# A change to a kernel

A Trainium2 kernel in raw Bass. Each change is traced through the code before it is run; then its result is given, and at the end why.

## The inputs

From the reference program:

~~~python
kernel_name = 'mk_xattn_seq_d2_seqx_r8_fb2a8a'
~~~

The reference program's inputs, by name, type and shape:

~~~text
x: float32 [128, 64, 128]
ctx_1024: float32 [128, 64, 128]
mask_BxS2_ik0: int32 [128, 64]
L0_xattn_Wq: float32 [128, 128]
L0_xattn_bq: float32 [128]
L0_xattn_Wk: float32 [128, 128]
L0_xattn_bk: float32 [128]
L0_xattn_Wv: float32 [128, 128]
L0_xattn_bv: float32 [128]
L0_xattn_gamma: float32 [128]
L0_xattn_beta: float32 [128]
L1_xattn_sa_wq: float32 [128, 128]
L1_xattn_sa_bq: float32 [128]
L1_xattn_sa_wk: float32 [128, 128]
L1_xattn_sa_bk: float32 [128]
L1_xattn_sa_wv: float32 [128, 128]
L1_xattn_sa_bv: float32 [128]
L1_xattn_sa_wo: float32 [128, 128]
L1_xattn_sa_bo: float32 [128]
L1_xattn_ca_wq: float32 [128, 128]
L1_xattn_ca_bq: float32 [128]
L1_xattn_ca_wk: float32 [128, 128]
L1_xattn_ca_bk: float32 [128]
L1_xattn_ca_wv: float32 [128, 128]
L1_xattn_ca_bv: float32 [128]
L1_xattn_ca_wo: float32 [128, 128]
L1_xattn_ca_bo: float32 [128]
L1_xattn_ff_w1: float32 [128, 512]
L1_xattn_ff_b1: float32 [512]
L1_xattn_ff_w2: float32 [512, 128]
L1_xattn_ff_b2: float32 [128]
L1_xattn_ln1_g: float32 [128]
L1_xattn_ln1_b: float32 [128]
L1_xattn_ln2_g: float32 [128]
L1_xattn_ln2_b: float32 [128]
L1_xattn_ln3_g: float32 [128]
L1_xattn_ln3_b: float32 [128]
~~~

## The kernel

This version passes the check below. Parts that the changes do not touch are left out, as marked.

~~~python
from contextlib import ExitStack
import numpy as np
import concourse.bass as bass
from concourse import mybir
F32 = mybir.dt.float32
ALU = mybir.AluOpType
ACT = mybir.ActivationFunctionType
AX = mybir.AxisListType
B, S, D, H, FF = 128, 64, 128, 16, 512
DH = D // H
P = 128
TILES = B * S // P
LAYERS = 3
G = LAYERS * TILES
HALF = H // 2
PAIRS = HALF // 2
VC = 2 * DH
EPS = 1e-5
SCALE = float(1.0 / np.sqrt(np.float32(DH)))
SLOTS = 4
FCH = FF // P
GROUP = 4
GROUPS = TILES // GROUP
SELF, CROSS = 1, 2
# ... lines 25 to 31 left out
    def value(self, k=0):
        return self.n + k if self.r is None else self.r * self.stride + (self.n + k)
    def rounds(self, k=0):
        n = (self.n - k) // self.stride
        return 16 * n if self.r is None else self.r * 16 + 16 * n
    @property
    def layer(self):
        return self.n // TILES
# ... lines 40 to 45 left out
def due(count):
    return not isinstance(count, int) or count >= 1
def walk_tiles(eng, step, before, after):
    for n in range(-before, 2 * SLOTS):
        step(At(n, SLOTS))
    for layer in range(LAYERS):
        first, last = layer * TILES + 2 * SLOTS, (layer + 1) * TILES - 2 * SLOTS
        with eng.Fori(0, (last - first) // SLOTS) as r:
            for k in range(SLOTS):
                step(At(first + k, SLOTS, r))
        end = G + after if layer == LAYERS - 1 else (layer + 1) * TILES + 2 * SLOTS
        for n in range(last, end):
            step(At(n, SLOTS))
def walk_groups(eng, step, before, after):
    for n in range(-before, 4):
        step(At(n, 2))
    with eng.Fori(0, (GROUPS - 8) // 2) as r:
        for k in range(2):
            step(At(4 + k, 2, r))
    for n in range(GROUPS - 4, GROUPS + after):
        step(At(n, 2))
def exists(g):
    return 0 <= g.n < G
def group_exists(j):
    return 0 <= j.n < GROUPS
def build(nc, a, out, mid):
    ctx = ExitStack()
    with ctx:
        def sb(name, shape, dt=F32):
            return ctx.enter_context(nc.sbuf_tensor(name, shape, dt))
        def bank(name):
            return ctx.enter_context(nc.psum_tensor(name, [P, 512], F32))
        def sem(name):
            return ctx.enter_context(nc.semaphore(name))
        ident = sb("ident", [P, P])
        head_mask = sb("head_mask", [P, H])
        neg_half = sb("neg_half", [P, GROUP])
        w_q = sb("w_q", [P, LAYERS, D])
        w_k = sb("w_k", [P, LAYERS, D])
        w_v = sb("w_v", [P, LAYERS, D])
        w_o = sb("w_o", [P, LAYERS, D])
        b_q = sb("b_q", [P, LAYERS])
        b_k = sb("b_k", [P, LAYERS])
        b_v = sb("b_v", [P, LAYERS, H // 2, DH])
        b_o = sb("b_o", [P, LAYERS, D])
        ln_g = sb("ln_g", [P, LAYERS + 1, D])
        ln_b = sb("ln_b", [P, LAYERS + 1, D])
        w_1 = sb("w_1", [P, FF])
        b_1 = sb("b_1", [P, FCH])
        w_2 = sb("w_2", [P, FCH, D])
        b_2 = sb("b_2", [P, D])
        mask_i = sb("mask_i", [P, TILES], mybir.dt.int32)
# ... lines 98 to 101 left out
        x_res = sb("x_res", [P, SLOTS, D])
        xcT = sb("xcT", [P, SLOTS, 2, P])
        QT = sb("QT", [P, SLOTS, P])
        KT = sb("KT", [P, SLOTS, P])
        Kx = sb("Kx", [P, 2, 2, H, S])
        v_sum = sb("v_sum", [P, 2, H // 2, DH])
        Vx = sb("Vx", [P, SLOTS, 2, H // 2, 2, VC])
        row_max = sb("row_max", [P, 2, H])
        shifted = sb("shifted", [P, 2, 2, HALF, S])
        probs = sb("probs", [P, 2, 2, HALF * S])
        PT = sb("PT", [P, 2, 2, PAIRS, P])
        OT = sb("OT", [P, 2, 2, P])
        inv_sum = sb("inv_sum", [P, 2, H])
        attn = sb("attn", [P, 2, H, DH])
        attnT = sb("attnT", [P, 2, P])
        y_x = sb("y_x", [P, D])
        z = sb("z", [P, SLOTS, D])
        stats = sb("stats", [P, 6])
        mean_var = sb("mean_var", [P, SLOTS, 2])
# ... lines 121 to 138 left out
        proj_bank = bank("proj_bank")
        score_bank = [bank("score_bank0"), bank("score_bank1")]
        pt_bank = [bank("pt_bank0"), bank("pt_bank1")]
        ot_bank = bank("ot_bank")
        tail_bank = bank("tail_bank")
        loaded = sem("loaded")
        consts_zero = sem("consts_zero")
        consts_band = sem("consts_band")
        consts_set = sem("consts_set")
        mask_cast = sem("mask_cast")
        mask_set = sem("mask_set")
        v_zeroed = sem("v_zeroed")
        v_ones = sem("v_ones")
        x_loaded = [sem(f"x_loaded{s}") for s in range(SLOTS)]
        c_loaded = [sem(f"c_loaded{s}") for s in range(SLOTS)]
        res_loaded = [sem(f"res_loaded{s}") for s in range(SLOTS)]
# ... lines 155 to 157 left out
        projected = sem("projected")
        k_ready = sem("k_ready")
        q_ready = sem("q_ready")
        v_added = sem("v_added")
        v_ready = sem("v_ready")
        k_spread = sem("k_spread")
        scored = [sem("scored0"), sem("scored1")]
# ... lines 165 to 169 left out
        pv_done = sem("pv_done")
# ... lines 171 to 175 left out
        attn_copied = sem("attn_copied")
        y_done = sem("y_done")
        tail_free = sem("tail_free")
        z_ready = sem("z_ready")
        stats_ready = sem("stats_ready")
        mean_ready = sem("mean_ready")
        var_ready = sem("var_ready")
# ... lines 183 to 212 left out
        def column(v, n):
            return v.rearrange("(c p) -> p c", p=n)
        def row(v):
            return v.rearrange("(a n) -> a n", a=1).to_broadcast([P, v.shape[0]])
        L1 = "L1_xattn_"
        kinds = ["L0_xattn_W", L1 + "sa_w", L1 + "ca_w"]
        biases = ["L0_xattn_b", L1 + "sa_b", L1 + "ca_b"]
        loads = []
        for n in range(LAYERS):
            loads += [(w_q[:, n, :], a[kinds[n] + "q"]), (w_k[:, n, :], a[kinds[n] + "k"]),
                      (w_v[:, n, :], a[kinds[n] + "v"]),
                      (b_q[:, n:n + 1], column(a[biases[n] + "q"], P)),
                      (b_k[:, n:n + 1], column(a[biases[n] + "k"], P))]
            for e in range(2):
                of_heads = a[biases[n] + "v"].rearrange("(c e d) -> e c d", e=2, d=DH)[e:e + 1, :, :]
                loads.append((b_v[e * S:(e + 1) * S, n, :, :], of_heads.to_broadcast([S, H // 2, DH])))
            if n:
                loads += [(w_o[:, n, :], a[kinds[n] + "o"]), (b_o[:, n, :], row(a[biases[n] + "o"]))]
        for n, (g, b) in enumerate([("L0_xattn_gamma", "L0_xattn_beta")] +
                                   [(L1 + f"ln{i}_g", L1 + f"ln{i}_b") for i in (1, 2, 3)]):
            loads += [(ln_g[:, n, :], row(a[g])), (ln_b[:, n, :], row(a[b]))]
        loads += [(w_1[:, :], a[L1 + "ff_w1"]), (b_1[:, :], column(a[L1 + "ff_b1"], P)),
                  (w_2[:, :, :], a[L1 + "ff_w2"].rearrange("(c p) n -> p c n", p=P)),
                  (b_2[:, :], row(a[L1 + "ff_b2"])),
                  (mask_i[:, :], a["mask_BxS2_ik0"].rearrange("(t b) s -> (b s) t", b=P // S))]
        LOADED = 16 * len(loads)
        @block.sync
        def _(sp):
            def weights_loaded(g):
                if g.r is not None:
                    sp.wait_ge(loaded, LOADED)
            def load_inputs(g):
                weights_loaded(g)
                if due(g.value(1 - SLOTS)):
                    sp.wait_ge(in_transposed, g.value(1 - SLOTS))
                src, tile = x_t if g.layer == 0 else mid_t[g.layer - 1], g.value(-g.layer * TILES)
                sp.dma_start(x_in[:, g.slot, :], tile_of(src, tile)).then_inc(x_loaded[g.slot], 16)
                if g.layer != SELF:
                    sp.dma_start(c_in[:, g.slot, :], tile_of(c_t, tile)).then_inc(c_loaded[g.slot], 16)
            def load_residual(g):
                weights_loaded(g)
                if due(g.value(1 - SLOTS)):
                    sp.wait_ge(z_ready, g.value(1 - SLOTS))
                src, tile = x_t if g.layer == 0 else mid_t[g.layer - 1], g.value(-g.layer * TILES)
                sp.dma_start(x_res[:, g.slot, :], tile_of(src, tile)).then_inc(res_loaded[g.slot], 16)
# ... lines 258 to 262 left out
            def step(i):
                if exists(i + 6):
                    load_inputs(i + 6)
                if exists(i):
                    load_residual(i)
                if exists(i - 3):
                    store(i - 3)
            with nc.allow_non_contiguous_dma(reason="biases and the mask, once"):
                for dst, src in loads:
                    sp.dma_start(dst, src).then_inc(loaded, 16)
            walk_tiles(sp, step, 6, 3)
            def load_group(j):
                weights_loaded(j)
                if due(j.value(-1)):
                    sp.wait_ge(f_z_ready, j.value(-1))
                sp.dma_start(f_in[:, j.par, :, :], group_of(mid_t[2], j.value())).then_inc(f_loaded[j.par], 16)
            def store_group(j):
# ... lines 280 to 293 left out
        def _(pe):
            def transpose_inputs(g):
                pe.wait_ge(x_loaded[g.slot], g.rounds(-SLOTS))
                if g.layer != SELF:
                    pe.wait_ge(c_loaded[g.slot], g.rounds(-SLOTS + (TILES if g.layer == CROSS else 0)))
                if due(g.value()):
                    pe.wait_ge(in_copied, g.value())
                last = nc.tensor.transpose(in_bank[:, 0:P], x_in[:, g.slot, :], ident[:, :])
                if g.layer != SELF:
                    last = nc.tensor.transpose(in_bank[:, P:2 * P], c_in[:, g.slot, :], ident[:, :])
                last.then_inc(in_transposed, 1)
            def project(g):
                kv = 0 if g.layer == SELF else 1
                pe.wait_ge(in_copied, g.value(1))
                if due(g.value()):
                    pe.wait_ge(v_ready, g.value())
                q_src, kv_src = xcT[:, g.slot, 0, :], xcT[:, g.slot, kv, :]
                nc.tensor.matmul(proj_bank[:, P:2 * P], w_k[:, g.layer, :], kv_src, start=True, stop=True)
                nc.tensor.matmul(proj_bank[:, 0:P], w_q[:, g.layer, :], q_src, start=True, stop=True)
                for b in range(2):
                    for e in range(2):
                        heads = w_v[:, g.layer, :].rearrange("p (c e d) -> p e c d", e=2, d=DH)[:, e, :, :]
                        last = nc.tensor.matmul(proj_bank[e * S:(e + 1) * S, 2 * P + b * S:2 * P + (b + 1) * S],
                                                kv_src[:, b * S:(b + 1) * S], heads, start=True, stop=True)
                last.then_inc(projected, 1)
            def score(g, h):
                pe.wait_ge(q_ready, g.value(1))
                pe.wait_ge(k_spread, g.value(1))
                if due(g.value()):
                    pe.wait_ge(shift_ready[h], g.value())
                for b in range(2):
                    last = nc.tensor.matmul(score_bank[h][b * S:(b + 1) * S, :],
                                            QT[:, g.slot, b * S:(b + 1) * S],
                                            Kx[:, g.par, b, h * HALF:(h + 1) * HALF, :],
                                            start=True, stop=True)
                last.then_inc(scored[h], 1)
            def transpose_probs(g, h):
                pe.wait_ge(exp_ready[h], g.value(1))
                if due(g.value()):
                    pe.wait_ge(pt_copied[h], g.value())
                for c in range(PAIRS):
                    last = nc.tensor.transpose(pt_bank[h][:, c * P:(c + 1) * P],
                                               probs[:, g.par, h, c * P:(c + 1) * P], ident[:, :])
                last.then_inc(probs_transposed[h], 1)
            def weigh_values(g, h):
                pe.wait_ge(pt_copied[h], g.value(1))
                if h == 0:
                    pe.wait_ge(v_ready, g.value(1))
                    if due(g.value()):
                        pe.wait_ge(ot_copied, g.value())
                for b in range(2):
                    for c in range(PAIRS):
                        last = nc.tensor.matmul(
                            ot_bank[32 * c:32 * c + 32, h * P + b * S:h * P + (b + 1) * S],
                            Vx[:, g.slot, b, h * PAIRS + c, :, :],
                            PT[:, g.par, h, c, b * S:(b + 1) * S], start=True, stop=True)
                if h == 1:
                    last.then_inc(pv_done, 1)
            def transpose_back(g):
                pe.wait_ge(ot_copied, g.value(1))
                if due(g.value()):
                    pe.wait_ge(tail_free, g.value())
                for h in range(2):
                    last = nc.tensor.transpose(tail_bank[:, h * P:(h + 1) * P], OT[:, g.par, h, :],
                                               ident[:, :])
                last.then_inc(o_back, 1)
            def transpose_attn(g):
                pe.wait_ge(attn_ready, g.value(1 - TILES))
                nc.tensor.transpose(tail_bank[:, 2 * P:3 * P], attn[:, g.par, :, :], ident[:, :])\
                    .then_inc(attn_transposed, 1)
            def project_out(g):
                pe.wait_ge(attn_copied, g.value(1 - TILES))
                nc.tensor.matmul(tail_bank[:, 3 * P:4 * P], attnT[:, g.par, :], w_o[:, g.layer, :],
                                 start=True, stop=True).then_inc(y_done, 1)
            def step(i):
                if exists(i):
                    transpose_probs(i, 0)
                if exists(i - 1):
                    transpose_back(i - 1)
                if exists(i):
                    transpose_probs(i, 1)
                if exists(i + 1):
                    score(i + 1, 0)
                if exists(i + 3):
                    project(i + 3)
                if exists(i - 1) and (i - 1).layer:
                    transpose_attn(i - 1)
                if exists(i):
                    weigh_values(i, 0)
                if exists(i + 1):
                    score(i + 1, 1)
                if exists(i - 1) and (i - 1).layer:
                    project_out(i - 1)
                if exists(i):
                    weigh_values(i, 1)
                if exists(i + 4):
                    transpose_inputs(i + 4)
            pe.wait_ge(consts_set, 2)
            pe.wait_ge(loaded, LOADED)
            walk_tiles(pe, step, 4, 1)
            hid_bank = score_bank + pt_bank
# ... lines 395 to 421 left out
            def group_step(j):
# ... lines 423 to 426 left out
                if group_exists(j):
                    down(j)
            pe.wait_ge(norm_ready, G)
            walk_groups(pe, group_step, 1, 0)
        @block.scalar
        def _(act):
            def copy_inputs(g):
                n = 1 if g.layer == SELF else 2
                act.wait_ge(in_transposed, g.value(1))
                if due(g.value(1 - SLOTS)):
                    act.wait_ge(projected, g.value(1 - SLOTS))
                nc.scalar.activation(xcT[:, g.slot, 0:n, :].rearrange("p n t -> p (n t)"),
                                     in_bank[:, 0:n * P], ACT.Copy).then_inc(in_copied, 1)
            def exponentials(g, h):
                if g.layer == 0:
                    act.wait_ge(mask_set, 1)
                act.wait_ge(shift_ready[h], g.value(1))
                if due(g.value(-1)):
                    act.wait_ge(probs_transposed[h], g.value(-1))
                if g.layer:
                    scale = SCALE
                elif g.r is None:
                    scale = row_scale[:, g.n:g.n + 1]
                else:
                    scale = row_scale[:, bass.ds(g.value(), 1)]
                nc.scalar.activation(probs[:, g.par, h, :],
                                     shifted[:, g.par, h, :, :].rearrange("p h k -> p (h k)"),
                                     ACT.Exp, scale=scale).then_inc(exp_ready[h], 1)
            def copy_pt(g, h):
                act.wait_ge(probs_transposed[h], g.value(1))
                if due(g.value(-1)):
                    act.wait_ge(pv_done, g.value(-1))
                nc.scalar.activation(PT[:, g.par, h, :, :].rearrange("p c q -> p (c q)"),
                                     pt_bank[h][:, :], ACT.Copy).then_inc(pt_copied[h], 1)
            def copy_ot(g):
                act.wait_ge(pv_done, g.value(1))
                if due(g.value(-1)):
                    act.wait_ge(o_back, g.value(-1))
                nc.scalar.activation(OT[:, g.par, :, :].rearrange("p h q -> p (h q)"),
                                     ot_bank[:, 0:2 * P], ACT.Copy).then_inc(ot_copied, 1)
# ... lines 467 to 472 left out
            def step(i):
                if exists(i):
                    copy_pt(i, 0)
                    copy_pt(i, 1)
                if exists(i - 1) and (i - 1).layer:
                    copy_attn(i - 1)
                if exists(i + 1):
                    exponentials(i + 1, 0)
                if exists(i + 4):
                    copy_inputs(i + 4)
                if exists(i):
                    copy_ot(i)
                if exists(i + 1):
                    exponentials(i + 1, 1)
            walk_tiles(act, step, 4, 1)
            hid_bank = score_bank + pt_bank
            def group_step(j):
# ... lines 490 to 502 left out
            walk_groups(act, group_step, 1, 0)
        @block.vector
        def _(dve):
            def take_projections(g):
                dve.wait_ge(projected, g.value(1))
                if due(g.value(1 - SLOTS)):
                    dve.wait_ge(k_spread, g.value(1 - SLOTS))
                first = g.layer == 0
                nc.vector.tensor_scalar(KT[:, g.slot, :], proj_bank[:, P:2 * P],
                                        b_k[:, g.layer:g.layer + 1], 0.0 if first else None,
                                        ALU.add, ALU.max if first else ALU.bypass).then_inc(k_ready, 1)
                if due(g.value(1 - SLOTS)):
                    dve.wait_ge(scored[1], g.value(1 - SLOTS))
                nc.vector.tensor_scalar(QT[:, g.slot, :], proj_bank[:, 0:P],
                                        b_q[:, g.layer:g.layer + 1], 0.0 if first else None,
                                        ALU.add, ALU.max if first else ALU.bypass).then_inc(q_ready, 1)
                if due(g.value(1 - SLOTS)):
                    dve.wait_ge(pv_done, g.value(1 - SLOTS))
                v_psum = proj_bank[:, 2 * P:3 * P].rearrange("p (b c d) -> p b c d", b=2, d=DH)
                if first:
                    bias = b_v[:, 0, :, :].unsqueeze(1).to_broadcast([P, 2, H // 2, DH])
                    if due(g.value()):
                        dve.wait_ge(v_ready, g.value())
                    nc.vector.tensor_tensor(v_sum[:, :, :, :], v_psum, bias, ALU.add).then_inc(v_added, 1)
                    dve.wait_ge(v_added, g.value(1))
                for e in range(2):
                    rows = slice(e * S, (e + 1) * S)
                    dst = Vx[rows, g.slot, :, :, e, 0:DH]
                    if first:
                        last = nc.vector.tensor_scalar(dst, v_sum[rows, :, :, :], 0.0, None, ALU.max)
                    else:
                        bias = b_v[rows, g.layer, :, :].unsqueeze(1).to_broadcast([S, 2, H // 2, DH])
                        last = nc.vector.tensor_tensor(dst, v_psum[rows, :, :, :], bias, ALU.add)
                last.then_inc(v_ready, 1)
            def maxima(g, h):
                dve.wait_ge(scored[h], g.value(1))
                nc.vector.tensor_reduce(row_max[:, g.par, h * HALF:(h + 1) * HALF],
                                        score_bank[h][:, :].rearrange("p (h k) -> p h k", k=S),
                                        AX.X, ALU.max).then_inc(max_ready[h], 1)
            def shift(g, h):
                dve.wait_ge(max_ready[h], g.value(1))
                if due(g.value(-1)):
                    dve.wait_ge(exp_ready[h], g.value(-1))
                top = row_max[:, g.par, h * HALF:(h + 1) * HALF].unsqueeze(2).to_broadcast([P, HALF, S])
                nc.vector.tensor_tensor(shifted[:, g.par, h, :, :],
                                        score_bank[h][:, :].rearrange("p (h k) -> p h k", k=S),
                                        top, ALU.subtract).then_inc(shift_ready[h], 1)
# ... lines 550 to 554 left out
            def normalise(g):
                dve.wait_ge(inv_ready, g.value(1))
                inv = inv_sum[:, g.par, :].unsqueeze(2).to_broadcast([P, H, DH])
                if g.layer:
                    if due(g.value(-1 - TILES)):
                        dve.wait_ge(attn_transposed, g.value(-1 - TILES))
                nc.vector.tensor_tensor(attn[:, g.par, :, :], tail_view()[:, :, 0:DH], inv, ALU.mult)\
                    .then_inc(attn_ready if g.layer else tail_free, 1)
            def residual(g):
                dve.wait_ge(res_loaded[g.slot], g.rounds(-SLOTS))
                if due(g.value(1 - SLOTS)):
                    dve.wait_ge(norm_ready, g.value(1 - SLOTS))
                if g.layer == 0:
                    dve.wait_ge(tail_free, g.value(1))
                    nc.vector.tensor_tensor(z[:, g.slot, :], attn[:, g.par, :, :].rearrange("p h d -> p (h d)"),
                                            x_res[:, g.slot, :], ALU.add).then_inc(z_ready, 1)
                else:
                    dve.wait_ge(y_done, g.value(1 - TILES))
                    nc.vector.tensor_tensor(y_x[:, :], tail_bank[:, 3 * P:4 * P], x_res[:, g.slot, :],
                                            ALU.add).then_inc(tail_free, 1)
                    dve.wait_ge(tail_free, g.value(1))
                    nc.vector.tensor_tensor(z[:, g.slot, :], y_x[:, :], b_o[:, g.layer, :],
                                            ALU.add).then_inc(z_ready, 1)
            def moments(g):
                dve.wait_ge(z_ready, g.value(1))
                nc.vector.bn_stats(stats[:, :], z[:, g.slot, :]).then_inc(stats_ready, 1)
                dve.wait_ge(v_ones, 2)
                dve.wait_ge(stats_ready, g.value(1))
                nc.vector.bn_aggr(mean_var[:, g.slot, :], stats[:, :]).then_inc(mean_ready, 1)
                dve.wait_ge(mean_ready, g.value(1))
                nc.vector.tensor_scalar(var_eps[:, g.slot:g.slot + 1], mean_var[:, g.slot, 1:2], EPS, None,
                                        ALU.add).then_inc(var_ready, 1)
# ... lines 587 to 591 left out
                                        rstd[:, g.slot:g.slot + 1], ALU.subtract, ALU.mult)\
                    .then_inc(norm_ready, 1)
            def step(i):
                if exists(i - 1):
                    invert(i - 1)
                if exists(i - 2):
                    layer_norm(i - 2)
                if exists(i - 1):
                    normalise(i - 1)
                if exists(i + 1):
                    maxima(i + 1, 0)
                if exists(i + 3):
                    take_projections(i + 3)
                if exists(i + 1):
                    shift(i + 1, 0)
                if exists(i + 1):
                    maxima(i + 1, 1)
                if exists(i - 1):
                    residual(i - 1)
                if exists(i + 1):
                    shift(i + 1, 1)
                if exists(i - 1):
                    moments(i - 1)
            nc.vector.memset(Vx[:, :, :, :, :, :].rearrange("p s b c e v -> p (s b c e v)"), 0.0)\
                .then_inc(v_zeroed, 1)
            dve.wait_ge(v_zeroed, 1)
            for e in range(2):
                nc.vector.memset(Vx[e * S:(e + 1) * S, :, :, :, e, DH:DH + 1]
                                 .rearrange("p s b c v -> p (s b c v)"), 1.0).then_inc(v_ones, 1)
            dve.wait_ge(loaded, LOADED)
            nc.vector.tensor_copy(mask_f[:, :], mask_i[:, :]).then_inc(mask_cast, 1)
            dve.wait_ge(mask_cast, 1)
            nc.vector.tensor_scalar(row_scale[:, :], mask_f[:, :], 0.0, SCALE, ALU.not_equal, ALU.mult)\
# ... lines 625 to 676 left out
        def _(pool):
            def spread_keys(g):
                pool.wait_ge(k_ready, g.value(1))
                if due(g.value(-1)):
                    pool.wait_ge(scored[1], g.value(-1))
                for b in range(2):
                    keys = KT[:, g.slot, b * S:(b + 1) * S].unsqueeze(1).to_broadcast([P, H, S])
                    only = head_mask[:, :].unsqueeze(2).to_broadcast([P, H, S])
                    last = nc.gpsimd.tensor_tensor(Kx[:, g.par, b, :, :], keys, only, ALU.mult)
                last.then_inc(k_spread, 1)
            def root(g):
                pool.wait_ge(var_ready, g.value(1))
                if due(g.value(1 - SLOTS)):
                    pool.wait_ge(norm_ready, g.value(1 - SLOTS))
                nc.gpsimd.tensor_tensor(rstd[:, g.slot:g.slot + 1], var_eps[:, g.slot:g.slot + 1],
                                        neg_half[:, 0:1], ALU.pow).then_inc(rstd_ready, 1)
            def scale(g):
                pool.wait_ge(norm_ready, g.value(1))
                if due(g.value()):
                    pool.wait_ge(out_ready, g.value())
                nc.gpsimd.tensor_tensor(scaled[:, :], normed[:, g.slot, :], ln_g[:, g.layer, :], ALU.mult)\
                    .then_inc(gamma_done, 1)
                if due(g.rounds()):
                    pool.wait_ge(stored[g.slot], g.rounds())
                pool.wait_ge(gamma_done, g.value(1))
                nc.gpsimd.tensor_tensor(x_out[:, g.slot, :], scaled[:, :], ln_b[:, g.layer, :], ALU.add)\
                    .then_inc(out_ready, 1)
            def step(i):
                if exists(i + 2):
                    spread_keys(i + 2)
                if exists(i - 2):
                    scale(i - 2)
                if exists(i - 1):
                    root(i - 1)
            nc.gpsimd.memset(ident[:, :], 0.0).then_inc(consts_zero, 1)
            nc.gpsimd.memset(head_mask[:, :], 1.0).then_inc(consts_zero, 1)
            nc.gpsimd.memset(neg_half[:, :], -0.5).then_inc(consts_zero, 1)
            pool.wait_ge(consts_zero, 3)
            nc.gpsimd.affine_select(out=ident[:, :], in_=ident[:, :], compare_op=ALU.not_equal, fill=1.0,
                                    base=0, pattern=[[-1, P]], channel_multiplier=1).then_inc(consts_set, 1)
            nc.gpsimd.affine_select(out=head_mask[:, :], in_=head_mask[:, :], compare_op=ALU.is_ge, fill=0.0,
                                    base=0, pattern=[[-DH, H]], channel_multiplier=1).then_inc(consts_band, 1)
            pool.wait_ge(consts_band, 1)
            nc.gpsimd.affine_select(out=head_mask[:, :], in_=head_mask[:, :], compare_op=ALU.is_ge, fill=0.0,
                                    base=DH - 1, pattern=[[DH, H]], channel_multiplier=-1)\
                .then_inc(consts_set, 1)
            pool.wait_ge(consts_set, 2)
            pool.wait_ge(loaded, LOADED)
            walk_tiles(pool, step, 3, 2)
            def group_root(j):
                pool.wait_ge(f_var_ready, j.value(1))
                if due(j.value(-1)):
                    pool.wait_ge(f_norm_ready, j.value(-1))
                nc.gpsimd.tensor_tensor(f_rstd[:, j.par, :], f_ve[:, j.par, :], neg_half[:, :], ALU.pow)\
                    .then_inc(f_rstd_ready, 1)
# ... lines 732 to 750 left out
def kernel(**inputs):
# ... lines 752 to 755 left out
    for name, value in inputs.items():
# ... lines 757 to 760 left out
        args[name] = nc.dram_tensor(name, v.shape, mybir.dt.from_np(v.dtype), kind="ExternalInput").ap()
    out = nc.dram_tensor("out", (B * S, D), F32, kind="ExternalOutput").ap()
    mid = [nc.dram_tensor(f"layer{n}_out", (B * S, D), F32, kind="Internal").ap() for n in range(LAYERS)]
# ... lines 764 to 767 left out
~~~

## The check

Each version is built for the chip and then run in the instruction-level simulator with its race detector on. The run must end, and the outputs must be finite and agree with the reference within bounds. A version can fail by a data race, a semaphore race, a deadlock, NaN or inf, wrong values, a read of memory that it has not written, or a refusal by the build. The simulator fills memory that was never written with NaN and refuses most reads of bytes that still belong to an earlier tile.

## Change 1, to the kernel above

~~~diff
--- before.py
+++ after.py
@@ -78,7 +78,8 @@
         def sem(name):
             return ctx.enter_context(nc.semaphore(name))
         ident = sb("ident", [P, P])
-        head_mask = sb("head_mask", [P, H])
+        head_mask = sb("head_mask", [P, 2, HALF])
+        own_head = sb("own_head", [P, HALF])
         neg_half = sb("neg_half", [P, GROUP])
         w_q = sb("w_q", [P, LAYERS, D])
         w_k = sb("w_k", [P, LAYERS, D])
@@ -86,7 +87,8 @@
         w_o = sb("w_o", [P, LAYERS, D])
         b_q = sb("b_q", [P, LAYERS])
         b_k = sb("b_k", [P, LAYERS])
-        b_v = sb("b_v", [P, LAYERS, H // 2, DH])
+        b_v = sb("b_v", [1, LAYERS, D])
+        ones_row = sb("ones_row", [1, S])
         b_o = sb("b_o", [P, LAYERS, D])
         ln_g = sb("ln_g", [P, LAYERS + 1, D])
         ln_b = sb("ln_b", [P, LAYERS + 1, D])
@@ -103,8 +105,7 @@
         xcT = sb("xcT", [P, SLOTS, 2, P])
         QT = sb("QT", [P, SLOTS, P])
         KT = sb("KT", [P, SLOTS, P])
-        Kx = sb("Kx", [P, 2, 2, H, S])
-        v_sum = sb("v_sum", [P, 2, H // 2, DH])
+        Kx = sb("Kx", [P, 2, 2, HALF, S])
         Vx = sb("Vx", [P, SLOTS, 2, H // 2, 2, VC])
         row_max = sb("row_max", [P, 2, H])
         shifted = sb("shifted", [P, 2, 2, HALF, S])
@@ -114,7 +115,7 @@
         inv_sum = sb("inv_sum", [P, 2, H])
         attn = sb("attn", [P, 2, H, DH])
         attnT = sb("attnT", [P, 2, P])
-        y_x = sb("y_x", [P, D])
+        x_bias = sb("x_bias", [P, SLOTS, D])
         z = sb("z", [P, SLOTS, D])
         stats = sb("stats", [P, 6])
         mean_var = sb("mean_var", [P, SLOTS, 2])
@@ -142,6 +143,7 @@
         ot_bank = bank("ot_bank")
         tail_bank = bank("tail_bank")
         loaded = sem("loaded")
+        loaded_late = sem("loaded_late")
         consts_zero = sem("consts_zero")
         consts_band = sem("consts_band")
         consts_set = sem("consts_set")
@@ -158,7 +160,6 @@
         projected = sem("projected")
         k_ready = sem("k_ready")
         q_ready = sem("q_ready")
-        v_added = sem("v_added")
         v_ready = sem("v_ready")
         k_spread = sem("k_spread")
         scored = [sem("scored0"), sem("scored1")]
@@ -176,6 +177,7 @@
         attn_copied = sem("attn_copied")
         y_done = sem("y_done")
         tail_free = sem("tail_free")
+        res_biased = sem("res_biased")
         z_ready = sem("z_ready")
         stats_ready = sem("stats_ready")
         mean_ready = sem("mean_ready")
@@ -217,25 +219,23 @@
         L1 = "L1_xattn_"
         kinds = ["L0_xattn_W", L1 + "sa_w", L1 + "ca_w"]
         biases = ["L0_xattn_b", L1 + "sa_b", L1 + "ca_b"]
-        loads = []
+        first_layer, late = [], [(mask_i[:, :], a["mask_BxS2_ik0"].rearrange("(t b) s -> (b s) t", b=P // S))]
         for n in range(LAYERS):
-            loads += [(w_q[:, n, :], a[kinds[n] + "q"]), (w_k[:, n, :], a[kinds[n] + "k"]),
+            loads = late if n else first_layer
+            loads += [(w_k[:, n, :], a[kinds[n] + "k"]), (w_q[:, n, :], a[kinds[n] + "q"]),
                       (w_v[:, n, :], a[kinds[n] + "v"]),
+                      (b_k[:, n:n + 1], column(a[biases[n] + "k"], P)),
                       (b_q[:, n:n + 1], column(a[biases[n] + "q"], P)),
-                      (b_k[:, n:n + 1], column(a[biases[n] + "k"], P))]
-            for e in range(2):
-                of_heads = a[biases[n] + "v"].rearrange("(c e d) -> e c d", e=2, d=DH)[e:e + 1, :, :]
-                loads.append((b_v[e * S:(e + 1) * S, n, :, :], of_heads.to_broadcast([S, H // 2, DH])))
+                      (b_v[:, n, :], a[biases[n] + "v"].rearrange("(a n) -> a n", a=1))]
             if n:
                 loads += [(w_o[:, n, :], a[kinds[n] + "o"]), (b_o[:, n, :], row(a[biases[n] + "o"]))]
         for n, (g, b) in enumerate([("L0_xattn_gamma", "L0_xattn_beta")] +
                                    [(L1 + f"ln{i}_g", L1 + f"ln{i}_b") for i in (1, 2, 3)]):
-            loads += [(ln_g[:, n, :], row(a[g])), (ln_b[:, n, :], row(a[b]))]
-        loads += [(w_1[:, :], a[L1 + "ff_w1"]), (b_1[:, :], column(a[L1 + "ff_b1"], P)),
-                  (w_2[:, :, :], a[L1 + "ff_w2"].rearrange("(c p) n -> p c n", p=P)),
-                  (b_2[:, :], row(a[L1 + "ff_b2"])),
-                  (mask_i[:, :], a["mask_BxS2_ik0"].rearrange("(t b) s -> (b s) t", b=P // S))]
-        LOADED = 16 * len(loads)
+            late += [(ln_g[:, n, :], row(a[g])), (ln_b[:, n, :], row(a[b]))]
+        late += [(w_1[:, :], a[L1 + "ff_w1"]), (b_1[:, :], column(a[L1 + "ff_b1"], P)),
+                 (w_2[:, :, :], a[L1 + "ff_w2"].rearrange("(c p) n -> p c n", p=P)),
+                 (b_2[:, :], row(a[L1 + "ff_b2"]))]
+        LOADED, LOADED_LATE = 16 * len(first_layer), 16 * len(late)
         @block.sync
         def _(sp):
             def weights_loaded(g):
@@ -263,14 +263,15 @@
             def step(i):
                 if exists(i + 6):
                     load_inputs(i + 6)
-                if exists(i):
-                    load_residual(i)
+                if exists(i + 1):
+                    load_residual(i + 1)
                 if exists(i - 3):
                     store(i - 3)
             with nc.allow_non_contiguous_dma(reason="biases and the mask, once"):
-                for dst, src in loads:
+                load_inputs(At(0, SLOTS))
+                for dst, src in first_layer:
                     sp.dma_start(dst, src).then_inc(loaded, 16)
-            walk_tiles(sp, step, 6, 3)
+            walk_tiles(sp, step, 5, 3)
             def load_group(j):
                 weights_loaded(j)
                 if due(j.value(-1)):
@@ -303,6 +304,8 @@
                     last = nc.tensor.transpose(in_bank[:, P:2 * P], c_in[:, g.slot, :], ident[:, :])
                 last.then_inc(in_transposed, 1)
             def project(g):
+                if g.n == TILES:
+                    pe.wait_ge(loaded_late, LOADED_LATE)
                 kv = 0 if g.layer == SELF else 1
                 pe.wait_ge(in_copied, g.value(1))
                 if due(g.value()):
@@ -310,21 +313,29 @@
                 q_src, kv_src = xcT[:, g.slot, 0, :], xcT[:, g.slot, kv, :]
                 nc.tensor.matmul(proj_bank[:, P:2 * P], w_k[:, g.layer, :], kv_src, start=True, stop=True)
                 nc.tensor.matmul(proj_bank[:, 0:P], w_q[:, g.layer, :], q_src, start=True, stop=True)
+                for e in range(2):
+                    bias = b_v[:, g.layer, :].rearrange("p (c e d) -> p e c d", e=2, d=DH)[:, e, :, :]
+                    nc.tensor.matmul(proj_bank[e * S:(e + 1) * S, 2 * P:3 * P], ones_row[:, :],
+                                     bias.unsqueeze(1).to_broadcast([1, 2, H // 2, DH]),
+                                     start=True, stop=False, skip_group_check=True)
                 for b in range(2):
                     for e in range(2):
                         heads = w_v[:, g.layer, :].rearrange("p (c e d) -> p e c d", e=2, d=DH)[:, e, :, :]
                         last = nc.tensor.matmul(proj_bank[e * S:(e + 1) * S, 2 * P + b * S:2 * P + (b + 1) * S],
-                                                kv_src[:, b * S:(b + 1) * S], heads, start=True, stop=True)
+                                                kv_src[:, b * S:(b + 1) * S], heads, start=False,
+                                                stop=True, skip_group_check=True)
                 last.then_inc(projected, 1)
             def score(g, h):
+                pe.wait_ge(consts_set, 2)
                 pe.wait_ge(q_ready, g.value(1))
                 pe.wait_ge(k_spread, g.value(1))
                 if due(g.value()):
                     pe.wait_ge(shift_ready[h], g.value())
+                rows = slice(h * HALF * DH, (h + 1) * HALF * DH)
                 for b in range(2):
                     last = nc.tensor.matmul(score_bank[h][b * S:(b + 1) * S, :],
-                                            QT[:, g.slot, b * S:(b + 1) * S],
-                                            Kx[:, g.par, b, h * HALF:(h + 1) * HALF, :],
+                                            QT[rows, g.slot, b * S:(b + 1) * S],
+                                            Kx[rows, g.par, b, :, :],
                                             start=True, stop=True)
                 last.then_inc(scored[h], 1)
             def transpose_probs(g, h):
@@ -351,8 +362,10 @@
                     last.then_inc(pv_done, 1)
             def transpose_back(g):
                 pe.wait_ge(ot_copied, g.value(1))
-                if due(g.value()):
+                if (g - 1).layer == 0 and due(g.value()):
                     pe.wait_ge(tail_free, g.value())
+                elif due(g.value()):
+                    pe.wait_ge(z_ready, g.value())
                 for h in range(2):
                     last = nc.tensor.transpose(tail_bank[:, h * P:(h + 1) * P], OT[:, g.par, h, :],
                                                ident[:, :])
@@ -362,6 +375,8 @@
                 nc.tensor.transpose(tail_bank[:, 2 * P:3 * P], attn[:, g.par, :, :], ident[:, :])\
                     .then_inc(attn_transposed, 1)
             def project_out(g):
+                if g.n == TILES:
+                    pe.wait_ge(loaded_late, LOADED_LATE)
                 pe.wait_ge(attn_copied, g.value(1 - TILES))
                 nc.tensor.matmul(tail_bank[:, 3 * P:4 * P], attnT[:, g.par, :], w_o[:, g.layer, :],
                                  start=True, stop=True).then_inc(y_done, 1)
@@ -370,24 +385,24 @@
                     transpose_probs(i, 0)
                 if exists(i - 1):
                     transpose_back(i - 1)
+                if exists(i + 2):
+                    project(i + 2)
+                if exists(i + 1):
+                    score(i + 1, 0)
+                if exists(i + 1):
+                    score(i + 1, 1)
                 if exists(i):
                     transpose_probs(i, 1)
-                if exists(i + 1):
-                    score(i + 1, 0)
-                if exists(i + 3):
-                    project(i + 3)
                 if exists(i - 1) and (i - 1).layer:
                     transpose_attn(i - 1)
                 if exists(i):
                     weigh_values(i, 0)
-                if exists(i + 1):
-                    score(i + 1, 1)
+                if exists(i + 3):
+                    transpose_inputs(i + 3)
                 if exists(i - 1) and (i - 1).layer:
                     project_out(i - 1)
                 if exists(i):
                     weigh_values(i, 1)
-                if exists(i + 4):
-                    transpose_inputs(i + 4)
             pe.wait_ge(consts_set, 2)
             pe.wait_ge(loaded, LOADED)
             walk_tiles(pe, step, 4, 1)
@@ -427,6 +442,7 @@
                 if group_exists(j):
                     down(j)
             pe.wait_ge(norm_ready, G)
+            pe.wait_ge(loaded_late, LOADED_LATE)
             walk_groups(pe, group_step, 1, 0)
         @block.scalar
         def _(act):
@@ -452,6 +468,27 @@
                 nc.scalar.activation(probs[:, g.par, h, :],
                                      shifted[:, g.par, h, :, :].rearrange("p h k -> p (h k)"),
                                      ACT.Exp, scale=scale).then_inc(exp_ready[h], 1)
+            def take_projections(g):
+                if g.n == TILES:
+                    act.wait_ge(loaded_late, LOADED_LATE)
+                func = ACT.Relu if g.layer == 0 else ACT.Identity
+                act.wait_ge(projected, g.value(1))
+                if due(g.value(1 - SLOTS)):
+                    act.wait_ge(k_spread, g.value(1 - SLOTS))
+                nc.scalar.activation(KT[:, g.slot, :], proj_bank[:, P:2 * P], func,
+                                     bias=b_k[:, g.layer:g.layer + 1]).then_inc(k_ready, 1)
+                if due(g.value(1 - SLOTS)):
+                    act.wait_ge(scored[1], g.value(1 - SLOTS))
+                nc.scalar.activation(QT[:, g.slot, :], proj_bank[:, 0:P], func,
+                                     bias=b_q[:, g.layer:g.layer + 1]).then_inc(q_ready, 1)
+                if due(g.value(1 - SLOTS)):
+                    act.wait_ge(pv_done, g.value(1 - SLOTS))
+                for e in range(2):
+                    rows = slice(e * S, (e + 1) * S)
+                    last = nc.scalar.activation(
+                        Vx[rows, g.slot, :, :, e, 0:DH],
+                        proj_bank[rows, 2 * P:3 * P].rearrange("p (b c d) -> p b c d", b=2, d=DH), func)
+                last.then_inc(v_ready, 1)
             def copy_pt(g, h):
                 act.wait_ge(probs_transposed[h], g.value(1))
                 if due(g.value(-1)):
@@ -473,17 +510,25 @@
             def step(i):
                 if exists(i):
                     copy_pt(i, 0)
+                if exists(i + 2):
+                    take_projections(i + 2)
+                if exists(i + 1):
+                    exponentials(i + 1, 0)
+                if exists(i):
                     copy_pt(i, 1)
                 if exists(i - 1) and (i - 1).layer:
                     copy_attn(i - 1)
-                if exists(i + 1):
-                    exponentials(i + 1, 0)
-                if exists(i + 4):
-                    copy_inputs(i + 4)
+                if exists(i + 3):
+                    copy_inputs(i + 3)
+                if exists(i + 1):
+                    exponentials(i + 1, 1)
                 if exists(i):
                     copy_ot(i)
-                if exists(i + 1):
-                    exponentials(i + 1, 1)
+            with nc.allow_non_contiguous_dma(reason="biases and the mask, once"):
+                for dst, src in late:
+                    act.dma_start(dst, src).then_inc(loaded_late, 16)
+            act.wait_ge(loaded, LOADED)
+            act.wait_ge(v_ones, 2)
             walk_tiles(act, step, 4, 1)
             hid_bank = score_bank + pt_bank
             def group_step(j):
@@ -503,37 +548,6 @@
             walk_groups(act, group_step, 1, 0)
         @block.vector
         def _(dve):
-            def take_projections(g):
-                dve.wait_ge(projected, g.value(1))
-                if due(g.value(1 - SLOTS)):
-                    dve.wait_ge(k_spread, g.value(1 - SLOTS))
-                first = g.layer == 0
-                nc.vector.tensor_scalar(KT[:, g.slot, :], proj_bank[:, P:2 * P],
-                                        b_k[:, g.layer:g.layer + 1], 0.0 if first else None,
-                                        ALU.add, ALU.max if first else ALU.bypass).then_inc(k_ready, 1)
-                if due(g.value(1 - SLOTS)):
-                    dve.wait_ge(scored[1], g.value(1 - SLOTS))
-                nc.vector.tensor_scalar(QT[:, g.slot, :], proj_bank[:, 0:P],
-                                        b_q[:, g.layer:g.layer + 1], 0.0 if first else None,
-                                        ALU.add, ALU.max if first else ALU.bypass).then_inc(q_ready, 1)
-                if due(g.value(1 - SLOTS)):
-                    dve.wait_ge(pv_done, g.value(1 - SLOTS))
-                v_psum = proj_bank[:, 2 * P:3 * P].rearrange("p (b c d) -> p b c d", b=2, d=DH)
-                if first:
-                    bias = b_v[:, 0, :, :].unsqueeze(1).to_broadcast([P, 2, H // 2, DH])
-                    if due(g.value()):
-                        dve.wait_ge(v_ready, g.value())
-                    nc.vector.tensor_tensor(v_sum[:, :, :, :], v_psum, bias, ALU.add).then_inc(v_added, 1)
-                    dve.wait_ge(v_added, g.value(1))
-                for e in range(2):
-                    rows = slice(e * S, (e + 1) * S)
-                    dst = Vx[rows, g.slot, :, :, e, 0:DH]
-                    if first:
-                        last = nc.vector.tensor_scalar(dst, v_sum[rows, :, :, :], 0.0, None, ALU.max)
-                    else:
-                        bias = b_v[rows, g.layer, :, :].unsqueeze(1).to_broadcast([S, 2, H // 2, DH])
-                        last = nc.vector.tensor_tensor(dst, v_psum[rows, :, :, :], bias, ALU.add)
-                last.then_inc(v_ready, 1)
             def maxima(g, h):
                 dve.wait_ge(scored[h], g.value(1))
                 nc.vector.tensor_reduce(row_max[:, g.par, h * HALF:(h + 1) * HALF],
@@ -561,19 +575,17 @@
                 nc.vector.tensor_tensor(attn[:, g.par, :, :], tail_view()[:, :, 0:DH], inv, ALU.mult)\
                     .then_inc(attn_ready if g.layer else tail_free, 1)
             def residual(g):
-                dve.wait_ge(res_loaded[g.slot], g.rounds(-SLOTS))
                 if due(g.value(1 - SLOTS)):
                     dve.wait_ge(norm_ready, g.value(1 - SLOTS))
                 if g.layer == 0:
+                    dve.wait_ge(res_loaded[g.slot], g.rounds(-SLOTS))
                     dve.wait_ge(tail_free, g.value(1))
                     nc.vector.tensor_tensor(z[:, g.slot, :], attn[:, g.par, :, :].rearrange("p h d -> p (h d)"),
                                             x_res[:, g.slot, :], ALU.add).then_inc(z_ready, 1)
                 else:
                     dve.wait_ge(y_done, g.value(1 - TILES))
-                    nc.vector.tensor_tensor(y_x[:, :], tail_bank[:, 3 * P:4 * P], x_res[:, g.slot, :],
-                                            ALU.add).then_inc(tail_free, 1)
-                    dve.wait_ge(tail_free, g.value(1))
-                    nc.vector.tensor_tensor(z[:, g.slot, :], y_x[:, :], b_o[:, g.layer, :],
+                    dve.wait_ge(res_biased, g.value(1 - TILES))
+                    nc.vector.tensor_tensor(z[:, g.slot, :], tail_bank[:, 3 * P:4 * P], x_bias[:, g.slot, :],
                                             ALU.add).then_inc(z_ready, 1)
             def moments(g):
                 dve.wait_ge(z_ready, g.value(1))
@@ -600,16 +612,14 @@
                     normalise(i - 1)
                 if exists(i + 1):
                     maxima(i + 1, 0)
-                if exists(i + 3):
-                    take_projections(i + 3)
+                if exists(i + 1):
+                    maxima(i + 1, 1)
                 if exists(i + 1):
                     shift(i + 1, 0)
                 if exists(i + 1):
-                    maxima(i + 1, 1)
+                    shift(i + 1, 1)
                 if exists(i - 1):
                     residual(i - 1)
-                if exists(i + 1):
-                    shift(i + 1, 1)
                 if exists(i - 1):
                     moments(i - 1)
             nc.vector.memset(Vx[:, :, :, :, :, :].rearrange("p s b c e v -> p (s b c e v)"), 0.0)\
@@ -618,7 +628,7 @@
             for e in range(2):
                 nc.vector.memset(Vx[e * S:(e + 1) * S, :, :, :, e, DH:DH + 1]
                                  .rearrange("p s b c v -> p (s b c v)"), 1.0).then_inc(v_ones, 1)
-            dve.wait_ge(loaded, LOADED)
+            dve.wait_ge(loaded_late, LOADED_LATE)
             nc.vector.tensor_copy(mask_f[:, :], mask_i[:, :]).then_inc(mask_cast, 1)
             dve.wait_ge(mask_cast, 1)
             nc.vector.tensor_scalar(row_scale[:, :], mask_f[:, :], 0.0, SCALE, ALU.not_equal, ALU.mult)\
@@ -680,9 +690,9 @@
                 if due(g.value(-1)):
                     pool.wait_ge(scored[1], g.value(-1))
                 for b in range(2):
-                    keys = KT[:, g.slot, b * S:(b + 1) * S].unsqueeze(1).to_broadcast([P, H, S])
-                    only = head_mask[:, :].unsqueeze(2).to_broadcast([P, H, S])
-                    last = nc.gpsimd.tensor_tensor(Kx[:, g.par, b, :, :], keys, only, ALU.mult)
+                    keys = KT[:, g.slot, b * S:(b + 1) * S].unsqueeze(1).to_broadcast([P, HALF, S])
+                    own = own_head[:, :].unsqueeze(2).to_broadcast([P, HALF, S])
+                    last = nc.gpsimd.tensor_tensor(Kx[:, g.par, b, :, :], keys, own, ALU.mult)
                 last.then_inc(k_spread, 1)
             def root(g):
                 pool.wait_ge(var_ready, g.value(1))
@@ -690,6 +700,11 @@
                     pool.wait_ge(norm_ready, g.value(1 - SLOTS))
                 nc.gpsimd.tensor_tensor(rstd[:, g.slot:g.slot + 1], var_eps[:, g.slot:g.slot + 1],
                                         neg_half[:, 0:1], ALU.pow).then_inc(rstd_ready, 1)
+            def bias_residual(g):
+                pool.wait_ge(res_loaded[g.slot], g.rounds(-SLOTS))
+                pool.wait_ge(z_ready, g.value(1 - SLOTS))
+                nc.gpsimd.tensor_tensor(x_bias[:, g.slot, :], x_res[:, g.slot, :], b_o[:, g.layer, :], ALU.add)\
+                    .then_inc(res_biased, 1)
             def scale(g):
                 pool.wait_ge(norm_ready, g.value(1))
                 if due(g.value()):
@@ -702,27 +717,35 @@
                 nc.gpsimd.tensor_tensor(x_out[:, g.slot, :], scaled[:, :], ln_b[:, g.layer, :], ALU.add)\
                     .then_inc(out_ready, 1)
             def step(i):
+                if exists(i - 2):
+                    root(i - 2)
                 if exists(i + 2):
                     spread_keys(i + 2)
-                if exists(i - 2):
-                    scale(i - 2)
-                if exists(i - 1):
-                    root(i - 1)
+                if exists(i) and (i).layer:
+                    bias_residual(i)
+                if exists(i - 3):
+                    scale(i - 3)
             nc.gpsimd.memset(ident[:, :], 0.0).then_inc(consts_zero, 1)
-            nc.gpsimd.memset(head_mask[:, :], 1.0).then_inc(consts_zero, 1)
+            nc.gpsimd.memset(head_mask[:, :, :], 1.0).then_inc(consts_zero, 1)
             nc.gpsimd.memset(neg_half[:, :], -0.5).then_inc(consts_zero, 1)
-            pool.wait_ge(consts_zero, 3)
+            nc.gpsimd.memset(ones_row[:, :], 1.0).then_inc(consts_zero, 1)
+            pool.wait_ge(consts_zero, 4)
             nc.gpsimd.affine_select(out=ident[:, :], in_=ident[:, :], compare_op=ALU.not_equal, fill=1.0,
                                     base=0, pattern=[[-1, P]], channel_multiplier=1).then_inc(consts_set, 1)
-            nc.gpsimd.affine_select(out=head_mask[:, :], in_=head_mask[:, :], compare_op=ALU.is_ge, fill=0.0,
-                                    base=0, pattern=[[-DH, H]], channel_multiplier=1).then_inc(consts_band, 1)
+            nc.gpsimd.affine_select(out=head_mask[:, :, :], in_=head_mask[:, :, :], compare_op=ALU.is_ge,
+                                    fill=0.0, base=0, pattern=[[-DH * HALF, 2], [-DH, HALF]],
+                                    channel_multiplier=1).then_inc(consts_band, 1)
             pool.wait_ge(consts_band, 1)
-            nc.gpsimd.affine_select(out=head_mask[:, :], in_=head_mask[:, :], compare_op=ALU.is_ge, fill=0.0,
-                                    base=DH - 1, pattern=[[DH, H]], channel_multiplier=-1)\
+            nc.gpsimd.affine_select(out=head_mask[:, :, :], in_=head_mask[:, :, :], compare_op=ALU.is_ge,
+                                    fill=0.0, base=DH - 1, pattern=[[DH * HALF, 2], [DH, HALF]],
+                                    channel_multiplier=-1).then_inc(consts_band, 1)
+            pool.wait_ge(consts_band, 2)
+            nc.gpsimd.tensor_tensor(own_head[:, :], head_mask[:, 0, :], head_mask[:, 1, :], ALU.add)\
                 .then_inc(consts_set, 1)
             pool.wait_ge(consts_set, 2)
             pool.wait_ge(loaded, LOADED)
-            walk_tiles(pool, step, 3, 2)
+            pool.wait_ge(loaded_late, LOADED_LATE)
+            walk_tiles(pool, step, 3, 3)
             def group_root(j):
                 pool.wait_ge(f_var_ready, j.value(1))
                 if due(j.value(-1)):
~~~

### Trace

1. Hunks in order.
   - `head_mask` becomes [P,2,HALF]; `own_head`, `ones_row`, `x_bias`, `loaded_late` and `res_biased` appear. `b_v` becomes [1,LAYERS,D], `Kx` halves, and `v_sum`, `y_x` and `v_added` go.
   - Loads split into `first_layer` (SP, `loaded`) and `late` (ACT, `loaded_late`).
   - SP loads tile 0 first; `load_residual` moves to i+1.
   - PE: a rank-1 V bias in `proj_bank`, 64-row scores, a `transpose_back` wait on `z_ready`, a new step order.
   - ACT takes `take_projections`; DVE loses it and reorders; `residual` reads `x_bias`.
   - Pool: new `spread_keys`, `bias_residual`, a root/scale shift, constants.

2. Constants. With H=16, DH=8, HALF=8, the first select keeps p − 64a − 8c ≥ 0 and the second keeps 7 + 64a + 8c − p ≥ 0. `own_head[p,c]` is therefore 1 exactly when (p mod 64)//8 = c. `consts_zero` is met by four memsets, and `consts_band` 1 then 2 separates the chained Pool operations. `consts_set` reaches 2 only after `ident` and `own_head`. `ones_row` is written before `pool.wait_ge(consts_zero, 4)`, so PE's wait on `consts_set` 2 covers it.

3. Does the half-size `Kx` still hold each head's keys? Rows 64h..64h+63 carry heads 8h..8h+7, and block c is non-zero only on the eight rows of head 8h+c. `QT[rows]` against `Kx[rows, par, b]` contracts 64 rows and gives the per-head product at columns 64c..64c+63. Operands start at partition 0 or 64 and outputs at b·64. The score matmuls of row tile 0 write only `score_bank[0]`, and row tile 64 writes only `score_bank[1]` in this phase, so the Trainium skill's warning about different row tiles in one bank is not triggered.

4. V bias. The rhs is [1,2,8,8] = 128 columns, lhsT is [1,64], and the output is 64 partitions × 128 columns. Question: do the start flags destroy anything? K and Q finish as single matmuls before the bias. By the Trainium skill's PSUM page, a first matmul clears bits over bank × quadrants, not data. e=0 clears quadrants 0–1 and sets columns 256–383; e=1 does the same for quadrants 2–3. All four V matmuls follow with `start=False`, so each adds to the bias exactly once; none clears another's bits. The K=1 and K=128 matmuls share row group 0, so they are not disjoint row tiles that run side by side.

5. ACT `take_projections`. The engine may read PSUM, and a [P,1] bias is legal. Relu in layer 0 matches max(·,0); Identity serves later layers. Reuse of slots: KT waits `k_spread` ≥ g−3, QT waits `scored[1]` ≥ g−3, Vx waits `pv_done` ≥ g−3, each meaning tile g−4 is done. `project(g)` waits `v_ready` ≥ g, incremented on the last of the four ACT reads; the skill calls that queue strict FIFO, which covers the earlier three. The V write is [64,2,8,8] on both sides. The memset of Vx is closed by `act.wait_ge(v_ones, 2)`.

6. Who waits for which load?
   - PE waits `loaded` before the walk, and `loaded_late` at `g.n == TILES` in both `project` and `project_out`, and again before groups. Tile 64 lies in the unrolled stretch 56..71, so `g.n` really equals 64 there.
   - ACT waits `loaded`, then `loaded_late` at tile 64.
   - DVE reads `mask_i` after `loaded_late`, and Pool waits for both.
   - Every wait names the full total, so no partial count from another DMA can satisfy it.

7. SP counts. `load_inputs(At(0))` precedes the weights, and the walk from −5 begins with tile 1, so tile 0 is loaded once. Tile 4 waits `in_transposed` ≥ 1. `load_residual(i+1)` begins at i=−1 with tile 0. For tile g it waits `z_ready` ≥ g−3.

8. Is that wait enough now that Pool reads `x_res`? In layers 1 and 2 `residual(g-4)` waits `res_biased` ≥ g−4+1−64 before it increments `z_ready`, so the Pool read is over. `bias_residual(64)` raises `res_biased` to 1 and `residual(64)` waits for 1. `x_bias` reuse waits `z_ready` ≥ g−3, so the DVE reader of tile g−4 has finished. The dropped `res_loaded` wait in DVE matters only to layer 0, which keeps it.

9. `tail_bank`. For g=64, `(g - 1).layer == 0` selects `tail_free` ≥ 64, which layer 0's 64 normalises supply. For g=65, `z_ready` ≥ 65 means `residual(64)` has read columns 384–511. That residual followed `y_done`, `attn_copied` and `normalise`, so the ACT and DVE reads of tile 64 are over. In layer 1's loop, base n ≥ 72 chooses `z_ready` consistently.

10. Deadlock, middle step i=20.
    - PE: `project(22)` needs `in_copied` 23 (ACT step 19); `score(21)` needs `k_spread` 22 (Pool step 19) and `shift_ready` 20 (DVE step 19).
    - ACT: `copy_pt(20,0)`, `take_projections(22)`, then `exponentials(21,0)`, which needs DVE `shift(21,0)`.
    - DVE reaches that after `layer_norm(18)`, whose `rstd` comes from `root(18)`, first in Pool step 20; that needs `moments(18)` from DVE step 19. Both maxima need only the scores, which PE issues before `transpose_probs(20,1)`.
    - `copy_attn(19)` precedes `project_out(19)`, and `residual(19)` comes after the shifts in DVE, so no ring forms.
    - `copy_inputs(23)` follows PE's transpose after `weigh_values(20,0)`, which needs only `copy_pt(20,0)`.
    - Pool `bias_residual(20)` needs SP step 19. SP's `store(17)` depends on Pool step 20, which looks back, not forward.

11. First and last trips. PE and ACT start tile 0 inputs at −3 and projections at −2; Pool's spread starts at −2, within its before of 3. Pool's after is now 3, so `scale(G-1)` runs at G+2, matching SP's store of G−1.

12. Does the later `scale(i-3)` expose `normed`? The head of `layer_norm` is left out. Pool waits `gamma_done` for g−4 at step g−1 before it issues `root(g)` at step g+2, so the read of that slot is finished before `rstd_ready` for g exists. The rstd slot waits `norm_ready` ≥ g−3.

13. The group functions are left out in part. PE enters that phase only after `norm_ready` G and `loaded_late`, so the shared score and transpose banks have been drained. Whether an unseen line still uses a removed name or `tail_free` is not shown. Space shrinks (`Kx` alone loses 8 KiB per partition).

14. No printed line yields a fault. The riskiest new access is the accumulation of V onto the bias in `proj_bank`, closed by issuing both `start=True, stop=False` bias matmuls before all four `start=False` ones; next is `x_bias`, closed by the `res_biased` and `z_ready` pair. The forecast is that the version passes, with residual doubt over builder rules for the K=1 operand and the unseen lines.

Verdict before the run: it passes the check (chance of passing: 83 in 100).

### Result

The version passed the check.

## Why change 1 passed

A near version failed with a data race:

~~~text
RaceCondition: Single-core race (core 0)
WRITE(Vx) without proper synchronization with prior op WRITE(Vx) which is DVE instruction #1, but this WRITE is only synchronized with DVE instructions through #0.
Prior Instruction I-7190 : DVE Memset out=[dt.float32@Vx_set:[[2048, 128], [1, 2048]]] mode=Const constant=0  update:S[v_zeroed]++1
Current Instruction I-5270 : ACT Activation out=[dt.float32@Vx_set:[[2048, 64], [32, 16], [1, 8]]] in=[dt.float32@proj_bank_set+256:[[512, 64], [1, 128]], 0, 1, 0] func=ActivationFunctionType.Relu 
~~~

From that version to this one (the hunks that bear on the fault; 3 others are left out):

~~~diff
--- before.py
+++ after.py
@@ -518,15 +520,14 @@
                     copy_attn(i - 1)
                 if exists(i + 3):
-                    take_projections(i + 3)
+                    copy_inputs(i + 3)
                 if exists(i + 1):
                     exponentials(i + 1, 1)
                 if exists(i):
                     copy_ot(i)
-                if exists(i + 4):
-                    copy_inputs(i + 4)
             with nc.allow_non_contiguous_dma(reason="biases and the mask, once"):
                 for dst, src in late:
                     act.dma_start(dst, src).then_inc(loaded_late, 16)
             act.wait_ge(loaded, LOADED)
+            act.wait_ge(v_ones, 2)
             walk_tiles(act, step, 4, 1)
             hid_bank = score_bank + pt_bank
~~~

The easiest place to break is the first write of `Vx` after `take_projections` moved from DVE to ACT. DVE still clears `Vx`: one memset to 0.0, `dve.wait_ge(v_zeroed, 1)`, then two memsets of the ones column that raise `v_ones`. The old code wrote V on DVE itself, after that `v_zeroed` wait.

On ACT nothing carries over. For tiles 0 to 3 the slot waits in `take_projections` are not due. For tiles 0 and 1 `projected` comes from PE, which has not waited for these memsets, and ACT's own first waits on DVE's later work, in `exponentials(0, 0)`, come after both writes. Only `act.wait_ge(v_ones, 2)` before the walk orders those writes. Both `v_ones` increments come from memsets behind the `v_zeroed` wait, so the value 2 covers the zero memset too.

The near version lacks that line. Its message names the pair: the DVE Memset I-7190, constant 0, which updates `v_zeroed`, and the ACT Relu I-5270, which writes 16 runs of 8 elements at step 32 in `Vx` on 64 partitions. The reordered PE, ACT and DVE steps add no wait on DVE before tile 0's V write, so the added wait is what removes this race. That reading comes from the code and the message. The rule, from a skill page, is that engines run in parallel and synchronize only through semaphores. A chip run: not run.

The trace in hindsight. The forecast was right. Step 5 decided it, closing the `Vx` memset with `act.wait_ge(v_ones, 2)`; step 14 ranked the V accumulation as riskiest instead.

Step 10 has false words:
- "shift_ready 20": `score(21)` waits for 21.
- "`copy_attn(19)` precedes `project_out(19)`" and "`bias_residual(20)` needs SP step 19": with TILES = 64, tiles 19 and 20 are layer 0, so none of the three runs there.
- `weigh_values(20,0)` "needs only `copy_pt(20,0)`": it also waits for `v_ready` 21 and `ot_copied` 20, which earlier ACT steps supply.

Step 12 leaned on the left-out `layer_norm`, and step 13 on left-out group code. The pass settles, for the check, the doubts over the K=1 operand and unseen uses of removed names.

To carry over. When the writes of a buffer move to another engine, check that the new engine waits for the old engine's initial memsets before its first write, because slot waits that are not due on the first trips give no order.
